# A change to a kernel

A Trainium2 kernel in raw Bass. Each change is traced through the code before it is run; then its result is given, and at the end why.

## The inputs

From the reference program:

~~~python
kernel_name = 'mk_recurrent_d1_jaxref_r4_e6d03b'
_drawn_inputs = setup_inputs
def setup_inputs(seed: int=0):
    np.random.seed(seed)
    _w = jnp.asarray
    def _L0_attn_setup():
        import jax, jax.numpy as jnp
        import numpy as np
        B, S, D = (8, 512, 256)
        key = jax.random.key(seed)
        k1, k2, k3, k4 = jax.random.split(key, 4)
        x = jax.random.normal(k1, (B, S, D), dtype=jnp.float32)
        W0 = jax.random.normal(k2, (D, D), dtype=jnp.float32) / jnp.sqrt(jnp.float32(D))
        Wkv = jax.random.normal(k3, (2 * D, D), dtype=jnp.float32) / jnp.sqrt(jnp.float32(D))
        bkv = jax.random.normal(k4, (2 * D,), dtype=jnp.float32) * 0.01
        eta = jnp.float32(0.1)
        return {'x': x, 'W0': W0, 'Wkv': Wkv, 'bkv': bkv, 'eta': eta}
    _L0_attn_in = _L0_attn_setup()
    def _L0_ffn_setup():
        import jax, jax.numpy as jnp
        import numpy as np
        HIDDEN = 256
        NUM_EXPERTS = 16
        TOP_K = 6
        EPS = 1e-10
        key = jax.random.key(seed)
        k1, k2, k3, k4 = jax.random.split(key, 4)
        tokens = jax.random.normal(k1, (4, 512, HIDDEN), dtype=jnp.float32)
        bound = 1.0 / np.sqrt(HIDDEN)
        router_w = jax.random.uniform(k2, (NUM_EXPERTS, HIDDEN), jnp.float32, -bound, bound)
        router_b = jax.random.uniform(k3, (NUM_EXPERTS,), jnp.float32, -bound, bound)
        expert_w = jax.random.normal(k4, (NUM_EXPERTS, HIDDEN, HIDDEN), dtype=jnp.float32) / np.sqrt(HIDDEN)
        return {'tokens': tokens, 'router_w': router_w, 'router_b': router_b, 'expert_w': expert_w}
    _L0_ffn_in = _L0_ffn_setup()
    _d = {'L0_attn_x': _L0_attn_in['x'], 'L0_attn_W0': _L0_attn_in['W0'], 'L0_attn_Wkv': _L0_attn_in['Wkv'], 'L0_attn_bkv': _L0_attn_in['bkv'], 'L0_attn_eta': _L0_attn_in['eta'], 'L0_ffn_router_w': _L0_ffn_in['router_w'], 'L0_ffn_router_b': _L0_ffn_in['router_b'], 'L0_ffn_expert_w': _L0_ffn_in['expert_w']}
    _x0 = _d['L0_attn_x']
    _d['L0_attn_x'] = jax.random.normal(jax.random.fold_in(jax.random.key(seed), 1), (8, 1024, 256), dtype=_x0.dtype)
    del _x0
    return _d
def setup_inputs(seed=0):
    import zlib
    import numpy as np
    out = dict(_drawn_inputs(seed))
    spreads = {}
    factors = {'L0_attn_bkv': 200.0}
    for name, (base, spread) in spreads.items():
        noise = np.random.default_rng([zlib.crc32(name.encode()), seed]).standard_normal(out[name].shape)
        drawn = base * np.exp(spread * noise) if base else spread * noise
        out[name] = jnp.asarray(drawn.astype(out[name].dtype))
    for name, factor in factors.items():
        out[name] = (out[name] * factor).astype(out[name].dtype)
    return out
~~~

## The kernel

This version passes the check below. Parts that the changes do not touch are left out, as marked.

~~~python
import concourse.bass as bass
from concourse import mybir
from contextlib import ExitStack
FP32 = mybir.dt.float32
FP16 = mybir.dt.float16
FP32R = mybir.dt.float32r
INT32 = mybir.dt.int32
ALU = mybir.AluOpType
ACT = mybir.ActivationFunctionType
AX = mybir.AxisListType
ALL_ADD = bass.bass_isa.ReduceOp.add
P = 128
BATCH, STEPS, D = 8, 1024, 256
CHUNK_STEPS = P // BATCH
CHUNKS = STEPS // CHUNK_STEPS
HALVES = D // P
EXPERTS, TOP_K = 16, 6
GROUPS = EXPERTS // 2
EXPERT_BANKS = 4
LN_EPS, EPS = 1e-5, 1e-10
# ... lines 21 to 27 stand in the diff
ACT_GROUPS = (1, 5)
DVE_GROUPS = tuple(g for g in range(GROUPS) if g not in ACT_GROUPS)
ZS = 2 * len(DVE_GROUPS)
PS = 2 * len(ACT_GROUPS)
MAGIC = 0x5F3759DF
EXPONENT = 0x7F800000
def program(nc, x_in, w0t_in, wvr_in, expert_in, b_in, rb_in, eta_in, out):
    ctx = ExitStack()
    with ctx:
# ... lines 37 to 40 left out
        def sem(name):
            return ctx.enter_context(nc.semaphore(name))
        x_all = sb("x_all", [P, CHUNKS, D])
        w_raw = sb("w_raw", [P, HALVES, EXPERTS, D])
        w_hi = sb("w_hi", [P, HALVES, EXPERTS, D], FP16)
        w_lo = sb("w_lo", [P, HALVES, EXPERTS, D], FP16)
        vr_raw = sb("vr_raw", [P, HALVES, VR])
        vr_hi = sb("vr_hi", [P, HALVES, VR], FP16)
        vr_lo = sb("vr_lo", [P, HALVES, VR], FP16)
        state = sb("state", [P, HALVES, D])
# ... lines 51 to 54 left out
        ident = sb("ident", [P, P])
# ... lines 56 to 58 left out
        squares_p = sb("squares_p", [P, 2 + W_LOTS])
        squares_all = sb("squares_all", [P, 2 + W_LOTS])
# ... lines 61 to 66 left out
        scale = sb("scale", [P, 2 + W_LOTS])
        unscale = sb("unscale", [P, 2 + W_LOTS])
        un_e = sb("un_e", [P, EXPERTS])
        q = sb("q", [P, 1])
        half_unq = sb("half_unq", [P, 1])
# ... lines 72 to 92 left out
        s3 = sb("s3", [P, P])
        s2 = sb("s2", [P, P])
        s1 = sb("s1", [P, P])
        s0 = sb("s0", [P, P])
# ... lines 97 to 102 left out
        state_hi = sb("state_hi", [P, HALVES, D], FP32R)
# ... lines 104 to 116 left out
        sel = sb("sel", [P, 2, EXPERTS])
# ... lines 118 to 123 left out
        factor = sb("factor", [P, 2, 1])
        gate = sb("gate", [P, 2, EXPERTS])
# ... lines 126 to 143 left out
        vr_loaded = sem("vr_loaded")
        w_loaded = [sem(f"w_loaded{n}") for n in range(W_LOTS)]
        stored = sem("stored")
        const_ready = sem("const_ready")
        mask_scaled = sem("mask_scaled")
        squares_ready = sem("squares_ready")
        all_ready = sem("all_ready")
        scale_ready = sem("scale_ready")
        hi_ready = sem("hi_ready")
        lo_ready = sem("lo_ready")
        setup_step = sem("setup_step")
        setup_pool = sem("setup_pool")
        state_ready = sem("state_ready")
        state_high = sem("state_high")
# ... lines 158 to 166 left out
        transposed = sem("transposed")
        xh_ready = sem("xh_ready")
        xt_ready = sem("xt_ready")
        xl_ready = sem("xl_ready")
# ... lines 171 to 176 stand in the diff
        p2_done = sem("p2_done")
        n2_ready = sem("n2_ready")
        p4_done = sem("p4_done")
        n4_ready = sem("n4_ready")
        p8_done = sem("p8_done")
        s3_ready = sem("s3_ready")
        s2_done = sem("s2_done")
        s2_ready = sem("s2_ready")
        s1_done = sem("s1_done")
        s1_ready = sem("s1_ready")
        s0_done = sem("s0_done")
        s0_ready = sem("s0_ready")
# ... lines 189 to 205 left out
        def past(k, n):
            return not isinstance(k, int) or k >= n
        def in_loop(eng, body):
            for k in range(FIRST):
                body(k, k % 2)
            with eng.Fori(0, (CHUNKS - FIRST - LAST) // 2) as pair:
                for r in range(2):
                    body(2 * pair + (FIRST + r), r)
            for k in range(CHUNKS - LAST, CHUNKS):
# ... lines 215 to 224 stand in the diff
            with sp.Fori(0, CHUNKS) as k:
                sp.wait_ge(out_ready, k + 1)
                sp.dma_start(out[:, k, :], x_all[:, k, :]).then_inc(stored, 16)
            sp.wait_ge(stored, 16 * CHUNKS)
        @block.gpsimd
        def _(pool):
            nc.gpsimd.memset(ident[:], 0.0).then_inc(setup_pool, 1)
# ... lines 232 to 234 left out
            nc.gpsimd.affine_select(out=ident[:], in_=ident[:], compare_op=ALU.not_equal, fill=1.0, base=0,
                                    pattern=[[-1, P]], channel_multiplier=1).then_inc(const_ready, 1)
            low3 = lower[:].rearrange("p (j r) -> p j r", r=BATCH)
            upp3 = upper[:].rearrange("p (j r) -> p j r", r=BATCH)
            nc.gpsimd.affine_select(out=low3, in_=low3, compare_op=ALU.is_ge, fill=0.0, base=-BATCH,
                                    pattern=[[-BATCH, CHUNK_STEPS], [0, BATCH]],
                                    channel_multiplier=1).then_inc(const_ready, 1)
            nc.gpsimd.affine_select(out=upp3, in_=upp3, compare_op=ALU.is_ge, fill=0.0, base=-1,
                                    pattern=[[BATCH, CHUNK_STEPS], [0, BATCH]],
                                    channel_multiplier=-1).then_inc(const_ready, 1)
            nc.gpsimd.memset(ones[:], 1.0).then_inc(const_ready, 1)
            nc.gpsimd.memset(neg_half[:], -0.5).then_inc(const_ready, 1)
            nc.gpsimd.memset(three_halves[:], 1.5).then_inc(const_ready, 1)
# ... lines 248 to 261 stand in the diff
                    nc.gpsimd.tensor_tensor(b, a, nvh[:, r, :], ALU.mult).then_inc(newton, 1)
                    pool.wait_ge(newton, base + (4 * n + 3))
                    nc.gpsimd.tensor_tensor(c, b, three_halves[:], ALU.add).then_inc(newton, 1)
                    pool.wait_ge(newton, base + (4 * n + 4))
                    if n == 2 and past(k, 2):
                        pool.wait_ge(xn_ready, k - 1)
                    nc.gpsimd.tensor_tensor(rs[n + 1][:, r, :], guess, c, ALU.mult).then_inc(newton, 1)
                    if n < 2:
# ... lines 270 to 282 stand in the diff
                pool.wait_ge(part_sum, 3 * (k + 1))
                pool.wait_ge(z_sum, 2 * k + 1)
                if past(k, 2):
                    pool.wait_ge(th_ready, k - 1)
                nc.gpsimd.tensor_tensor(z[:, r, :], zeo[:], parts[:], ALU.add).then_inc(z_sum, 1)
            def silu_of(k, r):
                pool.wait_ge(th_ready, k + 1)
                nc.gpsimd.tensor_tensor(zt[:], z[:, r, :], th[:, r, :], ALU.mult).then_inc(zt_ready, 1)
                pool.wait_ge(zt_ready, k + 1)
                if past(k, 2):
                    pool.wait_ge(sg_ready, k - 1)
                nc.gpsimd.tensor_tensor(silu2[:, r, :], z[:, r, :], zt[:], ALU.add).then_inc(silu_ready, 1)
            def low_rows(k, r):
                pool.wait_ge(rows_high, k + 1)
                nc.gpsimd.tensor_tensor(xn_lo[:], xn[:, r, :], xn_hi[:].bitcast(FP32),
                                        ALU.subtract).then_inc(rows_low, 1)
            def result(k, r):
                pool.wait_ge(sg_ready, k + 1)
                nc.gpsimd.tensor_tensor(x_all[:, k, :], sg[:, r, :], x_all[:, k, :],
# ... lines 302 to 307 stand in the diff
                pool.wait_ge(err_ready, k + 1)
                pool.wait_ge(v_ready, k + 1)
                if past(k, 2):
                    pool.wait_ge(sg_ready, k - 1)
                nc.gpsimd.tensor_tensor(y[:, r, :], err[:, r, :], v[:, r, :], ALU.add).then_inc(y_ready, 1)
                pool.wait_ge(part_step, PS * k + 2)
                if past(k, 1):
                    pool.wait_ge(part_sum, 3 * k)
                nc.gpsimd.tensor_tensor(psum01[:], part[:, r, 0, :], part[:, r, 1, :],
                                        ALU.add).then_inc(part_sum, 1)
                if past(k, 1):
                    result(k - 1, 1 - r)
                if exists(k + 3):
                    newton_steps(k + 3, 1 - r)
                pool.wait_ge(part_step, PS * k + 4)
                nc.gpsimd.tensor_tensor(psum23[:], part[:, r, 2, :], part[:, r, 3, :],
                                        ALU.add).then_inc(part_sum, 1)
                pool.wait_ge(part_sum, 3 * k + 2)
                if past(k, 1):
                    pool.wait_ge(z_sum, 2 * k)
                nc.gpsimd.tensor_tensor(parts[:], psum01[:], psum23[:], ALU.add).then_inc(part_sum, 1)
            in_loop(pool, body)
        @block.scalar
        def _(act):
            act.dma_start(vr_raw[:], wvr_in).then_inc(vr_loaded, 16)
            act.dma_start(state[:], w0t_in).then_inc(small_loaded, 16)
# ... lines 334 to 342 stand in the diff
                    act.wait_ge(group_done[EXPERT_BANKS - 1], 2 * (k - 1))
                nc.scalar.activation(xt_hi[:, r, :, :], t_bank[:, :, 0:P], ACT.Copy,
                                     scale=X_SCALE).then_inc(xh_ready, 1)
            def transposed_out(k):
                if past(k, 1):
                    act.wait_ge(gram_done, k)
                nc.scalar.activation(xt[:], t_bank[:, :, 0:P], ACT.Copy).then_inc(xt_ready, 1)
            def tx_out(k, r):
                act.wait_ge(tx_done, k + 1)
                if past(k, 1):
                    act.wait_ge(err_ready, k)
                nc.scalar.activation(tx_hi[:], mem_bank[:, 0:D].rearrange("p (h t) -> p h t", h=HALVES), ACT.Copy)
                nc.scalar.activation(neg_t1[:], mem_bank[:, D:D + 1], ACT.Copy, scale=-1.0).then_inc(tx_ready, 1)
            def high_rows(k, r):
                if past(k, 1):
# ... lines 358 to 364 left out
            def high_state(k):
                act.wait_ge(state_ready, k + 1)
                nc.scalar.activation(state_hi[:], state[:], ACT.Copy).then_inc(state_high, 1)
            def group(k, r, n):
                g = ACT_GROUPS[n]
                bank = g % EXPERT_BANKS
# ... lines 371 to 376 stand in the diff
                    e = 2 * g + j
                    nc.scalar.activation(part[:, r, 2 * n + j, :], e_bank[bank][:, j * D:(j + 1) * D], ACT.Copy,
                                         scale=gate[:, r, e:e + 1]).then_inc(part_step, 1)
            def squares(k):
                act.wait_ge(p2_done, k + 1)
                nc.scalar.activation(n2[:, 0:P - 16], inv_bank[:, 0, 0:P - 16], ACT.Copy)
                nc.scalar.activation(n2t[:, 16:P], inv_bank[:, 1, 16:P], ACT.Copy).then_inc(n2_ready, 1)
            def fourths(k):
                act.wait_ge(p4_done, k + 1)
                nc.scalar.activation(n4[:, 0:P - 32], inv_bank[:, 0, 0:P - 32], ACT.Copy)
                nc.scalar.activation(n4t[:, 64:P], inv_bank[:, 1, 64:P], ACT.Copy).then_inc(n4_ready, 1)
            def exponent(k, r):
                act.wait_ge(route, ROUTE * k + 3)
                nc.scalar.activation(ex[:, r, 0:EXPERTS], logit[:, r, :], ACT.Exp, bias=neg_max[:, r, :],
                                     accum_out=ex_sum[:, r, :]).then_inc(ex_ready, 1)
            def tanh_of(k, r):
                act.wait_ge(z_sum, 2 * (k + 1))
                if past(k, 2):
                    act.wait_ge(silu_ready, k - 1)
                nc.scalar.activation(th[:, r, :], z[:, r, :], ACT.Tanh, scale=0.5).then_inc(th_ready, 1)
            def lot_squares(n):
                act.wait_ge(w_loaded[n], 16)
                lot = slice(n * LOT, (n + 1) * LOT)
                nc.scalar.activation(w_lo[:, :, lot, :].rearrange("p h e d -> p h (e d)"),
# ... lines 401 to 407 stand in the diff
                                     scale=scale[:, 2 + n:3 + n]).then_inc(hi_ready, 1)
            act.wait_ge(vr_loaded, 16)
            nc.scalar.activation(vr_lo[:, :, 0:D], vr_raw[:, :, 0:D], ACT.Square,
# ... lines 411 to 430 stand in the diff
                tx_out(k, r)
                if exists(k + 1):
# ... lines 433 to 443 stand in the diff
                if exists(k + 1):
                    squares(k + 1)
                    exponent(k + 1, 1 - r)
                high_state(k)
                if exists(k + 1):
                    fourths(k + 1)
                group(k, r, 1)
            in_loop(act, body)
            last = CHUNKS - 1
            tanh_of(last, last % 2)
        @block.vector
        def _(dve):
            def stats_waits(k):
                dve.wait_ge(x_loaded, 16 if isinstance(k, int) and k < HEAD else 16 * (k - (HEAD - 2)))
            def stats_first(k, r):
                nc.vector.bn_stats(stats[:, r, :], x_all[:, k, :]).then_inc(stat_step, 1)
            def stats_second_waits(k):
                if past(k, 2):
# ... lines 462 to 465 left out
            def guess_of(k, r):
                base = STAT * k
                dve.wait_ge(stat_step, base + 2)
                nc.vector.tensor_scalar(vare[:, r, :], mv[:, r, 1:2], LN_EPS, None, ALU.add).then_inc(stat_step, 1)
# ... lines 470 to 473 left out
                nc.vector.tensor_scalar(rs[0][:, r, :].bitcast(INT32), half_bits[:, r, :], -1.0, float(MAGIC),
                                        ALU.mult, ALU.add).then_inc(stat_step, 1)
            def stats_of(k, r):
                stats_waits(k)
                stats_first(k, r)
                stats_second_waits(k)
                stats_second(k, r)
                guess_of(k, r)
            def normalize(k, r):
                dve.wait_ge(newton, NEWTON * (k + 1))
                if past(k, 2):
                    dve.wait_ge(grad_done, k - 1)
                nc.vector.tensor_scalar(xn[:, r, :], x_all[:, k, :], mv[:, r, 0:1], rs[3][:, r, :],
                                        ALU.subtract, ALU.mult).then_inc(xn_ready, 1)
            steps = [0]
            def link(ins):
                steps[0] += 1
# ... lines 491 to 497 stand in the diff
                                             ALU.logical_shift_right))
                link(nc.vector.tensor_scalar(shifted[:, c], halved[:, c], float(129 << 22), None, ALU.add))
                link(nc.vector.tensor_scalar(power[:, c].bitcast(INT32), shifted[:, c], EXPONENT, None,
                                             ALU.bitwise_and))
                link(nc.vector.reciprocal(rpower[:, c], power[:, c]))
                link(nc.vector.tensor_scalar(unscale[:, c], power[:, c], 1.0 / (W_TOP * X_SCALE), None, ALU.mult))
                nc.vector.tensor_scalar(scale[:, c], rpower[:, c], W_TOP, None, ALU.mult).then_inc(scale_ready, 1)
            def lot_low(n):
                lot = slice(n * LOT, (n + 1) * LOT)
                dve.wait_ge(hi_ready, 3 + n)
                nc.vector.scalar_tensor_tensor(
                    out=w_lo[:, :, lot, :].rearrange("p h e d -> p h (e d)"),
                    in0=w_raw[:, :, lot, :].rearrange("p h e d -> p h (e d)"), scalar=scale[:, 2 + n:3 + n],
                    in1=w_hi[:, :, lot, :].rearrange("p h e d -> p h (e d)"), op0=ALU.mult,
                    op1=ALU.subtract).then_inc(lo_ready, 1)
            def low_parts(k, r):
                dve.wait_ge(xh_ready, k + 1)
                if past(k, 1):
                    dve.wait_ge(group_done[EXPERT_BANKS - 1], 2 * (k - 1)) if past(k, 2) else None
                dve.wait_ge(xt_ready, k + 1)
                nc.vector.scalar_tensor_tensor(out=xt_lo[:, r, :, :], in0=t_bank[:, :, 0:P], scalar=X_SCALE,
                                               in1=xt_hi[:, r, :, :], op0=ALU.mult,
                                               op1=ALU.subtract).then_inc(xl_ready, 1)
            def gram_out(k):
                dve.wait_ge(gram_done, k + 1)
                nc.vector.tensor_tensor(n1[:], inv_bank[:, 0, :], lower[:], ALU.mult)
                nc.vector.tensor_tensor(n1t[:], inv_bank[:, 0, :], upper[:], ALU.mult).then_inc(n1_ready, 1)
# ... lines 525 to 539 left out
            def top_gates(k, r):
                base = ROUTE * k
                nc.vector.max(top_e[:, r, :], ex[:, r, 0:EXPERTS]).then_inc(route, 1)
                dve.wait_ge(route, base + 4)
                nc.vector.memset(top_e[:, r, TOP_K:8], -1.0).then_inc(route, 1)
                dve.wait_ge(route, base + 5)
                nc.vector.tensor_scalar(ex_eps[:, r, :], ex_sum[:, r, :], EPS, None, ALU.mult).then_inc(route, 1)
                nc.vector.match_replace(rest[:, r, :], top_e[:, r, :], ex[:, r, :], 0.0).then_inc(route, 1)
                dve.wait_ge(route, base + 7)
                nc.vector.scalar_tensor_tensor(out=sel[:, r, :], in0=ex[:, r, 0:EXPERTS], scalar=1.0,
                                               in1=rest[:, r, 0:EXPERTS], op0=ALU.mult, op1=ALU.subtract,
                                               accum_out=sel_sum[:, r, :]).then_inc(route, 1)
            def gates_norm(k, r):
                base = ROUTE * k
                dve.wait_ge(route, base + 8)
                nc.vector.tensor_tensor(denom[:, r, :], ex_eps[:, r, :], sel_sum[:, r, :], ALU.add).then_inc(route, 1)
                dve.wait_ge(route, base + 9)
                nc.vector.reciprocal(rdenom[:, r, :], denom[:, r, :]).then_inc(route, 1)
                dve.wait_ge(route, base + 10)
                nc.vector.tensor_scalar(acc[:, r, :], sel_sum[:, r, :], rdenom[:, r, :], EPS, ALU.mult,
                                        ALU.max).then_inc(route, 1)
                nc.vector.tensor_scalar(eps_term[:, r, :], sel_sum[:, r, :], rdenom[:, r, :], EPS, ALU.mult,
                                        ALU.mult).then_inc(route, 1)
            def gates_scaled(k, r):
                base = ROUTE * k
                dve.wait_ge(route, base + 11)
                nc.vector.reciprocal(racc[:, r, :], acc[:, r, :]).then_inc(route, 1)
                dve.wait_ge(route, base + 13)
                nc.vector.tensor_tensor(factor[:, r, :], rdenom[:, r, :], racc[:, r, :], ALU.mult).then_inc(route, 1)
# ... lines 569 to 576 stand in the diff
            def add_product(k, done, dst, src, first, op, ready):
                dve.wait_ge(done, k + 1)
                nc.vector.tensor_tensor(dst[:, first:P], src[:, first:P], inv_bank[:, 0, first:P], op).then_inc(ready, 1)
            def low_tx(k):
                dve.wait_ge(tx_ready, k + 1)
                nc.vector.tensor_tensor(tx_lo[:], mem_bank[:, 0:D].rearrange("p (h t) -> p h t", h=HALVES),
                                        tx_hi[:].bitcast(FP32), ALU.subtract).then_inc(tx_low, 1)
            def low_err(k, r):
                dve.wait_ge(err_high, k + 1)
                nc.vector.tensor_tensor(err_lo[:], err[:, r, :], err_hi[:].bitcast(FP32),
                                        ALU.subtract).then_inc(err_low, 1)
            def low_state(k):
                dve.wait_ge(state_high, k + 1)
                nc.vector.tensor_tensor(state_lo[:], state[:], state_hi[:].bitcast(FP32),
                                        ALU.subtract).then_inc(state_low, 1)
            def err_out(k, r):
                dve.wait_ge(err_done, k + 1)
                dve.wait_ge(tx_ready, k + 1)
                if past(k, 2):
                    dve.wait_ge(y_ready, k - 1)
                nc.vector.scalar_tensor_tensor(out=err[:, r, :], in0=b_row[:], scalar=neg_t1[:], in1=mem_bank[:, 0:D],
                                               op0=ALU.mult, op1=ALU.add).then_inc(err_ready, 1)
            def update(k):
                dve.wait_ge(grad_done, k + 1)
                flat = state[:].rearrange("p h e -> p (h e)")
                nc.vector.scalar_tensor_tensor(out=flat, in0=mem_bank[:], scalar=neg_c[:], in1=flat,
                                               op0=ALU.mult, op1=ALU.add).then_inc(state_ready, 1)
            def group(k, r, n):
                g = DVE_GROUPS[n]
                bank = g % EXPERT_BANKS
                base = ZS * k
# ... lines 608 to 613 stand in the diff
                    e = 2 * g + j
                    src = e_bank[bank][:, j * D:(j + 1) * D]
                    if n == 0:
                        nc.vector.tensor_scalar(zacc[:, r, j, :], src, gate[:, r, e:e + 1],
                                                None if j else eps_term[:, r, :], ALU.mult,
                                                ALU.bypass if j else ALU.add).then_inc(z_step, 1)
                    else:
                        dve.wait_ge(z_step, base + (2 * n + j - 1))
                        nc.vector.scalar_tensor_tensor(out=zacc[:, r, j, :], in0=src, scalar=gate[:, r, e:e + 1],
                                                       in1=zacc[:, r, j, :], op0=ALU.mult,
                                                       op1=ALU.add).then_inc(z_step, 1)
            def gated(k, r):
                dve.wait_ge(silu_ready, k + 1)
                dve.wait_ge(y_ready, k + 1)
                if past(k, 2):
                    dve.wait_ge(out_ready, k - 1)
                nc.vector.scalar_tensor_tensor(out=sg[:, r, :], in0=silu2[:, r, :], scalar=half_unq[:],
# ... lines 631 to 684 stand in the diff
                if nxt:
                    logits_out(k + 1, 1 - r)
                low_err(k, r)
                if nxt:
                    top_logit_waits(k + 1)
                    gram_out(k + 1)
                    top_logit(k + 1, 1 - r)
                if nnn:
# ... lines 693 to 699 stand in the diff
                    guess_of(k + 3, 1 - r)
                group(k, r, 1)
# ... lines 702 to 708 stand in the diff
                group(k, r, 2)
                if nn:
                    normalize(k + 2, r)
                if nxt:
# ... lines 713 to 719 stand in the diff
                    add_product(k + 1, s1_done, s1, s2, 16, ALU.add, s1_ready)
                    gates_norm(k + 1, 1 - r)
                group(k, r, 4)
                if nxt:
                    add_product(k + 1, s0_done, s0, s1, 8, ALU.subtract, s0_ready)
                    gates_scaled(k + 1, 1 - r)
                group(k, r, 5)
# ... lines 727 to 730 left out
            nc.vector.tensor_tensor(zeo[:], zacc[:, r, 0, :], zacc[:, r, 1, :], ALU.add).then_inc(z_sum, 1)
            dve.wait_ge(part_sum, 3 * (k + 1))
            dve.wait_ge(z_sum, 2 * k + 1)
            nc.vector.tensor_tensor(z[:, r, :], zeo[:], parts[:], ALU.add).then_inc(z_sum, 1)
            dve.wait_ge(th_ready, k + 1)
            dve.wait_ge(z_sum, 2 * k + 2)
            nc.vector.scalar_tensor_tensor(out=silu2[:, r, :], in0=th[:, r, :], scalar=1.0, in1=z[:, r, :],
                                           op0=ALU.add, op1=ALU.mult).then_inc(silu_ready, 1)
# ... lines 739 to 741 left out
            nc.vector.tensor_tensor(x_all[:, k, :], sg[:, r, :], x_all[:, k, :], ALU.add).then_inc(out_ready, 1)
        @block.tensor
        def _(pe):
            def transposes(k, r):
# ... lines 746 to 748 left out
                for h in range(HALVES):
                    last = nc.tensor.transpose(t_bank[:, h, 0:P], xn[:, r, h * P:(h + 1) * P], ident[:])
                last.then_inc(transposed, 1)
            def split_product(dst, r, hi, lo):
# ... lines 753 to 755 left out
                for h in range(HALVES):
                    last = nc.tensor.matmul(dst, xt_lo[:, r, h, :], hi(h), start=False, stop=(h == HALVES - 1))
# ... lines 758 to 764 left out
            def gram(k):
                pe.wait_ge(xt_ready, k + 1)
                for h in range(HALVES):
                    last = nc.tensor.matmul(inv_bank[:, 0, :], xt[:, h, :], xt[:, h, :], start=(h == 0),
                                            stop=(h == HALVES - 1))
                last.then_inc(gram_done, 1)
            def squares(k):
                pe.wait_ge(n1_ready, k + 1)
                nc.tensor.matmul(inv_bank[:, 0, 0:P - 16], n1t[:], n1[:, 0:P - 16], start=True, stop=True)
                nc.tensor.matmul(inv_bank[:, 1, 16:P], n1[:], n1t[:, 16:P], start=True, stop=True).then_inc(p2_done, 1)
            def fourths(k):
                pe.wait_ge(n2_ready, k + 1)
                nc.tensor.matmul(inv_bank[:, 0, 0:P - 32], n2t[:], n2[:, 0:P - 32], start=True, stop=True)
                nc.tensor.matmul(inv_bank[:, 1, 64:P], n2[:], n2t[:, 64:P], start=True, stop=True).then_inc(p4_done, 1)
# ... lines 779 to 793 left out
            def errors(k):
# ... lines 795 to 799 left out
                for h in range(HALVES):
                    nc.tensor.matmul(dst, tx_hi[:, h, :], state_hi[:, h, :], start=(h == 0), stop=False)
                    nc.tensor.matmul(dst, tx_hi[:, h, :], state_lo[:, h, :], start=False, stop=False)
                    last = nc.tensor.matmul(dst, tx_lo[:, h, :], state_hi[:, h, :], start=False,
                                            stop=(h == HALVES - 1))
                last.then_inc(err_done, 1)
            def gradient(k):
# ... lines 807 to 810 left out
                for h in range(HALVES):
                    dst, rows = mem_bank[:, h * D:(h + 1) * D], slice(h * P, (h + 1) * P)
                    nc.tensor.matmul(dst, xn_hi[:, rows], err_hi[:], start=True, stop=False)
                    nc.tensor.matmul(dst, xn_hi[:, rows], err_lo[:], start=False, stop=False)
                    last = nc.tensor.matmul(dst, xn_lo[:, rows], err_hi[:], start=False, stop=True)
                last.then_inc(grad_done, 1)
            def experts(k, r, g):
                bank = g % EXPERT_BANKS
                if isinstance(k, int) and k == 0 and g < EXPERT_BANKS:
# ... lines 820 to 824 left out
                    n = DVE_GROUPS.index((g - EXPERT_BANKS) % GROUPS)
                    pe.wait_ge(z_step, ZS * (k if g >= EXPERT_BANKS else k - 1) + 2 * (n + 1))
                if isinstance(k, int) and k == 0:
                    pe.wait_ge(hi_ready, 3 + 2 * g // LOT)
# ... lines 829 to 841 stand in the diff
            product(0, s2_ready, n2, s2, 16, s1_done)
            product(0, s1_ready, n1, s1, 8, s0_done)
            def body(k, r):
# ... lines 845 to 850 left out
                if more:
                    values_and_logits(k + 1, 1 - r)
                    gram(k + 1)
                experts(k, r, 1)
                gradient(k)
                if more:
                    squares(k + 1)
                experts(k, r, 2)
                if more:
                    fourths(k + 1)
# ... lines 861 to 864 left out
                if more:
                    product(k + 1, s3_ready, n4, s3, 32, s2_done)
# ... lines 867 to 902 left out
~~~

## The check

Each version is built for the chip and then run in the instruction-level simulator with its race detector on. The run must end, and the outputs must be finite and agree with the reference within bounds. A version can fail by a data race, a semaphore race, a deadlock, NaN or inf, wrong values, a read of memory that it has not written, or a refusal by the build. The simulator fills memory that was never written with NaN and refuses most reads of bytes that still belong to an earlier tile.

## Change 1, to the kernel above

~~~diff
--- before.py
+++ after.py
@@ -21,7 +21,8 @@
 VR = D + EXPERTS
 X_SCALE = 256.0
 W_TOP = 16384.0
-W_LOTS = 4
+W_LOTS = 8
+FIRST_LOTS = 2
 LOT = EXPERTS // W_LOTS
 HEAD = 3
 FIRST, LAST = 2, 4
@@ -171,6 +172,7 @@
         vr_done = sem("vr_done")
         v_ready = sem("v_ready")
         route = sem("route")
+        first_gates_ready = sem("first_gates_ready")
         ex_ready = sem("ex_ready")
         gram_done = sem("gram_done")
         n1_ready = sem("n1_ready")
@@ -215,10 +217,16 @@
                 body(k, k % 2)
         def exists(k):
             return not isinstance(k, int) or k < CHUNKS
+        def load_lot(eng, n):
+            lot = slice(n * LOT, (n + 1) * LOT)
+            eng.dma_start(w_raw[:, :, lot, :], expert_in[:, :, lot, :]).then_inc(w_loaded[n], 16)
         block = ctx.enter_context(nc.Block())
         @block.sync
         def _(sp):
             sp.dma_start(x_all[:, 0:HEAD, :], x_in[:, 0:HEAD, :]).then_inc(x_loaded, 16)
+            sp.wait_ge(vr_loaded, 16)
+            for n in range(FIRST_LOTS, W_LOTS):
+                load_lot(sp, n)
             with sp.Fori(HEAD, CHUNKS) as k:
                 sp.wait_ge(x_loaded, 16 * (k - (HEAD - 1)))
                 sp.dma_start(x_all[:, k, :], x_in[:, k, :]).then_inc(x_loaded, 16)
@@ -248,14 +256,17 @@
             nc.gpsimd.memset(ex[:], -1.0).then_inc(const_ready, 1)
             for t in (n2, n2t, n4, n4t):
                 nc.gpsimd.memset(t[:], 0.0).then_inc(const_ready, 1)
-            pool.wait_ge(const_ready, 1)
-            for t in (s3, s2, s1, s0):
-                nc.gpsimd.tensor_copy(t[:], ident[:]).then_inc(const_ready, 1)
+            def all_squares(first, last):
+                pool.wait_ge(squares_ready, last)
+                nc.gpsimd.partition_all_reduce(squares_all[:, first:last], squares_p[:, first:last], P,
+                                               ALL_ADD).then_inc(all_ready, 1)
             def newton_steps(k, r):
                 pool.wait_ge(stat_step, STAT * (k + 1))
                 base = NEWTON * k
                 nc.gpsimd.tensor_tensor(nvh[:, r, :], vare[:, r, :], neg_half[:], ALU.mult).then_inc(newton, 1)
                 for n in range(3):
+                    if isinstance(k, int) and k == 0 and n == 2:
+                        all_squares(0, 2)
                     guess, a, b, c = rs[n][:, r, :], nt_a[:, r, n:n + 1], nt_b[:, r, n:n + 1], nt_c[:, r, n:n + 1]
                     nc.gpsimd.tensor_tensor(a, guess, guess, ALU.mult).then_inc(newton, 1)
                     pool.wait_ge(newton, base + (4 * n + 2))
@@ -270,13 +281,14 @@
                         pool.wait_ge(newton, base + (4 * n + 5))
             pool.wait_ge(const_ready, 7)
             newton_steps(0, 0)
+            pool.wait_ge(const_ready, 1)
+            for t in (s3, s2, s1, s0):
+                nc.gpsimd.tensor_copy(t[:], ident[:]).then_inc(const_ready, 1)
+            all_squares(2, 4)
             newton_steps(1, 1)
-            for n in range(2 + W_LOTS):
-                pool.wait_ge(squares_ready, n + 1)
-                nc.gpsimd.partition_all_reduce(squares_all[:, n:n + 1], squares_p[:, n:n + 1], P,
-                                               ALL_ADD).then_inc(all_ready, 1)
-                if n == 2:
-                    newton_steps(2, 0)
+            all_squares(4, 6)
+            newton_steps(2, 0)
+            all_squares(6, 8)
             def z_total(k, r):
                 pool.wait_ge(z_step, ZS * (k + 1))
                 nc.gpsimd.tensor_tensor(zeo[:], zacc[:, r, 0, :], zacc[:, r, 1, :], ALU.add).then_inc(z_sum, 1)
@@ -302,6 +314,8 @@
                                         ALU.add).then_inc(out_ready, 1)
             def body(k, r):
                 low_rows(k, r)
+                if not past(k, 1):
+                    all_squares(8, 10)
                 if past(k, 1):
                     z_total(k - 1, 1 - r)
                     silu_of(k - 1, 1 - r)
@@ -334,9 +348,8 @@
             act.dma_start(b_row[:], b_in.broadcast_to([P, D])).then_inc(small_loaded, 16)
             act.dma_start(rb_row[:], rb_in.broadcast_to([P, EXPERTS])).then_inc(small_loaded, 16)
             act.dma_start(eta[:], eta_in.broadcast_to([P, 1])).then_inc(small_loaded, 16)
-            for n in range(W_LOTS):
-                act.dma_start(w_raw[:, :, n * LOT:(n + 1) * LOT, :],
-                              expert_in[:, :, n * LOT:(n + 1) * LOT, :]).then_inc(w_loaded[n], 16)
+            for n in range(FIRST_LOTS):
+                load_lot(act, n)
             def high_parts(k, r):
                 act.wait_ge(transposed, k + 1)
                 if past(k, 2):
@@ -371,6 +384,8 @@
                 act.wait_ge(group_done[bank], 2 * k + (g // EXPERT_BANKS + 1))
                 if n == 0:
                     act.wait_ge(route, ROUTE * (k + 1))
+                    if not past(k, 1):
+                        act.wait_ge(first_gates_ready, 1)
                     if past(k, 2):
                         act.wait_ge(part_sum, 3 * (k - 1))
                 for j in range(2):
@@ -401,7 +416,7 @@
                                      w_raw[:, :, lot, :].rearrange("p h e d -> p h (e d)"), ACT.Square,
                                      accum_out=squares_p[:, 2 + n:3 + n]).then_inc(squares_ready, 1)
             def lot_high(n):
-                act.wait_ge(scale_ready, 2)
+                act.wait_ge(scale_ready, 2 + n // 2)
                 lot = slice(n * LOT, (n + 1) * LOT)
                 nc.scalar.activation(w_hi[:, :, lot, :].rearrange("p h e d -> p h (e d)"),
                                      w_raw[:, :, lot, :].rearrange("p h e d -> p h (e d)"), ACT.Copy,
@@ -411,20 +426,24 @@
                                  accum_out=squares_p[:, 0:1]).then_inc(squares_ready, 1)
             nc.scalar.activation(vr_lo[:, :, D:VR], vr_raw[:, :, D:VR], ACT.Square,
                                  accum_out=squares_p[:, 1:2]).then_inc(squares_ready, 1)
-            lot_squares(0)
             act.wait_ge(scale_ready, 1)
             nc.scalar.activation(vr_hi[:, :, 0:D], vr_raw[:, :, 0:D], ACT.Copy, scale=scale[:, 0:1]).then_inc(hi_ready, 1)
             nc.scalar.activation(vr_hi[:, :, D:VR], vr_raw[:, :, D:VR], ACT.Copy,
                                  scale=scale[:, 1:2]).then_inc(hi_ready, 1)
-            act.wait_ge(const_ready, 15)
             high_parts(0, 0)
             transposed_out(0)
-            for n in range(1, W_LOTS):
-                lot_squares(n)
+            lot_squares(0)
+            lot_squares(1)
+            act.wait_ge(const_ready, 11)
             squares(0)
+            lot_squares(2)
+            fourths(0)
             exponent(0, 0)
-            fourths(0)
             lot_high(0)
+            lot_squares(3)
+            lot_high(1)
+            lot_squares(4)
+            lot_squares(5)
             def body(k, r):
                 if exists(k + 1):
                     high_parts(k + 1, 1 - r)
@@ -433,11 +452,16 @@
                     transposed_out(k + 1)
                 high_rows(k, r)
                 if not past(k, 1):
-                    lot_high(1)
+                    lot_high(2)
+                    lot_squares(6)
                 high_err(k, r)
                 if not past(k, 1):
-                    lot_high(2)
+                    lot_squares(7)
                     lot_high(3)
+                    lot_high(4)
+                    lot_high(5)
+                    lot_high(6)
+                    lot_high(7)
                 if past(k, 1):
                     tanh_of(k - 1, 1 - r)
                 group(k, r, 0)
@@ -491,7 +515,7 @@
                 ins.then_inc(setup_step, 1)
                 dve.wait_ge(setup_step, steps[0])
             def scales_of(first, last):
-                dve.wait_ge(all_ready, last)
+                dve.wait_ge(all_ready, last // 2)
                 c = slice(first, last)
                 link(nc.vector.tensor_scalar(clamped[:, c], squares_all[:, c], 2.0 ** -40, None, ALU.max))
                 link(nc.vector.tensor_scalar(halved[:, c], clamped[:, c].bitcast(INT32), 1, None,
@@ -569,8 +593,16 @@
                 dve.wait_ge(route, base + 14)
                 if past(k, 2):
                     dve.wait_ge(part_step, PS * (k - 1))
-                nc.vector.scalar_tensor_tensor(out=gate[:, r, :], in0=sel[:, r, :], scalar=factor[:, r, :],
-                                               in1=un_e[:], op0=ALU.mult, op1=ALU.mult).then_inc(route, 1)
+                if past(k, 1):
+                    nc.vector.scalar_tensor_tensor(out=gate[:, r, :], in0=sel[:, r, :], scalar=factor[:, r, :],
+                                                   in1=un_e[:], op0=ALU.mult, op1=ALU.mult).then_inc(route, 1)
+                else:
+                    nc.vector.tensor_scalar(gate[:, r, :], sel[:, r, :], factor[:, r, :], None,
+                                            ALU.mult).then_inc(route, 1)
+            def first_gates():
+                link(nc.vector.tensor_copy(un_e[:].rearrange("p (n e) -> p n e", e=LOT),
+                                           unscale[:, 2:2 + W_LOTS].unsqueeze(2).broadcast_to([P, W_LOTS, LOT])))
+                nc.vector.tensor_tensor(gate[:, 0, :], gate[:, 0, :], un_e[:], ALU.mult).then_inc(first_gates_ready, 1)
             def identity_plus_eighth(k):
                 dve.wait_ge(p8_done, k + 1)
                 nc.vector.tensor_tensor(s3[:, 64:P], inv_bank[:, 0, 64:P], ident[:, 64:P], ALU.add).then_inc(s3_ready, 1)
@@ -608,6 +640,8 @@
                 dve.wait_ge(group_done[bank], 2 * k + (g // EXPERT_BANKS + 1))
                 if n == 0:
                     dve.wait_ge(route, ROUTE * (k + 1))
+                    if not past(k, 1):
+                        dve.wait_ge(first_gates_ready, 1)
                     if past(k, 2):
                         dve.wait_ge(z_sum, 2 * (k - 1))
                 for j in range(2):
@@ -631,54 +665,60 @@
                                                in1=y[:, r, :], op0=ALU.mult, op1=ALU.mult).then_inc(sg_ready, 1)
             for k in range(2):
                 stats_of(k, k)
-            for k in range(2):
-                normalize(k, k)
-            stats_of(2, 0)
             dve.wait_ge(small_loaded, 64)
             link(nc.vector.tensor_scalar(neg_c[:], eta[:], -2.0 / (BATCH * D), None, ALU.mult))
             dve.wait_ge(const_ready, 3)
             link(nc.vector.tensor_scalar(c_pos[:], neg_c[:], -1.0, None, ALU.mult))
+            scales_of(0, 2)
+            normalize(0, 0)
+            dve.wait_ge(scale_ready, 1)
+            link(nc.vector.tensor_scalar(q[:], scale[:, 0:1], X_SCALE, None, ALU.mult))
+            nc.vector.tensor_scalar(half_unq[:], unscale[:, 0:1], 0.5, None, ALU.mult)
             nc.vector.tensor_scalar(lower[:], lower[:], c_pos[:], None, ALU.mult).then_inc(mask_scaled, 1)
             nc.vector.tensor_scalar(upper[:], upper[:], c_pos[:], None, ALU.mult).then_inc(mask_scaled, 1)
-            dve.wait_ge(vr_loaded, 16)
-            link(nc.vector.tensor_tensor(state[:], state[:], vr_raw[:, :, 0:D], ALU.subtract))
-            scales_of(0, 2)
             for n, c in ((0, slice(0, D)), (1, slice(D, VR))):
                 dve.wait_ge(hi_ready, n + 1)
                 nc.vector.scalar_tensor_tensor(out=vr_lo[:, :, c], in0=vr_raw[:, :, c], scalar=scale[:, n:n + 1],
                                                in1=vr_hi[:, :, c], op0=ALU.mult, op1=ALU.subtract).then_inc(lo_ready, 1)
-            link(nc.vector.tensor_scalar(q[:], scale[:, 0:1], X_SCALE, None, ALU.mult))
-            nc.vector.tensor_scalar(half_unq[:], unscale[:, 0:1], 0.5, None, ALU.mult)
+            low_parts(0, 0)
             nc.vector.tensor_scalar(b_row[:], b_row[:], q[:], None, ALU.mult).then_inc(setup_step, 1)
             steps[0] += 1
-            link(nc.vector.tensor_scalar(state[:], state[:], q[:], None, ALU.mult))
-            nc.vector.tensor_copy(state_hi[:], state[:]).then_inc(state_high, 1)
-            low_state(0)
+            b_scaled = steps[0]
             dve.wait_ge(mask_scaled, 2)
-            dve.wait_ge(const_ready, 15)
-            low_parts(0, 0)
+            gram_out(0)
+            link(nc.vector.tensor_tensor(state[:], state[:], vr_raw[:, :, 0:D], ALU.subtract))
+            dve.wait_ge(setup_step, b_scaled)
             logits_out(0, 0)
             top_logit_waits(0)
-            gram_out(0)
+            link(nc.vector.tensor_scalar(state[:], state[:], q[:], None, ALU.mult))
             top_logit(0, 0)
-            scales_of(2, 2 + W_LOTS)
-            link(nc.vector.tensor_copy(un_e[:].rearrange("p (n e) -> p n e", e=LOT),
-                                       unscale[:, 2:2 + W_LOTS].unsqueeze(2).broadcast_to([P, W_LOTS, LOT])))
+            nc.vector.tensor_copy(state_hi[:], state[:]).then_inc(state_high, 1)
+            scales_of(2, 4)
+            low_state(0)
             dve.wait_ge(ex_ready, 1)
+            dve.wait_ge(const_ready, 15)
+            identity_plus_eighth(0)
             top_gates(0, 0)
-            identity_plus_eighth(0)
+            normalize(1, 1)
+            add_product(0, s2_done, s2, s3, 32, ALU.add, s2_ready)
+            lot_low(0)
+            add_product(0, s1_done, s1, s2, 16, ALU.add, s1_ready)
             gates_norm(0, 0)
-            add_product(0, s2_done, s2, s3, 32, ALU.add, s2_ready)
+            stats_of(2, 0)
+            scales_of(4, 6)
+            add_product(0, s0_done, s0, s1, 8, ALU.subtract, s0_ready)
+            lot_low(1)
             gates_scaled(0, 0)
-            add_product(0, s1_done, s1, s2, 16, ALU.add, s1_ready)
-            lot_low(0)
-            add_product(0, s0_done, s0, s1, 8, ALU.subtract, s0_ready)
+            scales_of(6, 8)
             def body(k, r):
                 nxt, nn, nnn = exists(k + 1), exists(k + 2), exists(k + 3)
                 low_tx(k)
                 if nxt:
                     low_parts(k + 1, 1 - r)
-                group(k, r, 0)
+                if past(k, 1):
+                    group(k, r, 0)
+                else:
+                    lot_low(2)
                 err_out(k, r)
                 if nnn:
                     stats_waits(k + 3)
@@ -693,7 +733,10 @@
                     stats_first(k + 3, 1 - r)
                     stats_second_waits(k + 3)
                 if not past(k, 1):
-                    lot_low(1)
+                    lot_low(3)
+                    scales_of(8, 10)
+                    first_gates()
+                    group(k, r, 0)
                 update(k)
                 if nnn:
                     stats_second(k + 3, 1 - r)
@@ -702,7 +745,7 @@
                 if past(k, 1):
                     gated(k - 1, 1 - r)
                 else:
-                    lot_low(2)
+                    lot_low(4)
                 low_state(k + 1)
                 if nxt:
                     identity_plus_eighth(k + 1)
@@ -713,7 +756,9 @@
                     add_product(k + 1, s2_done, s2, s3, 32, ALU.add, s2_ready)
                     dve.wait_ge(ex_ready, k + 2)
                 if not past(k, 1):
-                    lot_low(3)
+                    lot_low(5)
+                    lot_low(6)
+                    lot_low(7)
                 group(k, r, 3)
                 if nxt:
                     top_gates(k + 1, 1 - r)
@@ -829,13 +874,13 @@
                     pe.wait_ge(lo_ready, 3 + 2 * g // LOT)
                 split_product(e_bank[bank][:], r, lambda h: w_hi[:, h, 2 * g:2 * g + 2, :],
                               lambda h: w_lo[:, h, 2 * g:2 * g + 2, :]).then_inc(group_done[bank], 1)
-            pe.wait_ge(const_ready, 15)
+            pe.wait_ge(const_ready, 1)
             transposes(0, 0)
+            gram(0)
+            squares(0)
             pe.wait_ge(hi_ready, 2)
             pe.wait_ge(lo_ready, 2)
             values_and_logits(0, 0)
-            gram(0)
-            squares(0)
             fourths(0)
             eighth(0)
             product(0, s3_ready, n4, s3, 32, s2_done)
~~~

### Trace

1. The hunks, in order.
- Constants: `W_LOTS` 8, so `LOT` is 2; new `FIRST_LOTS` 2. `scale`, `unscale`, `squares_p` and `squares_all` become 10 columns wide.
- New semaphore `first_gates_ready`; `w_loaded` becomes 8 semaphores.
- `load_lot`; SP loads lots 2..7 after `vr_loaded`, ACT loads lots 0 and 1.
- Pool: `all_squares` reduces two columns at a time; the s3..s0 copies move behind `newton_steps(0, 0)`; `all_squares(8, 10)` goes into body 0.
- ACT: `lot_high` waits `2 + n // 2`; setup is reordered; `const_ready` 15 becomes 11; `group` waits `first_gates_ready` at k=0.
- DVE: `scales_of` waits `last // 2`; the k=0 gate is made without `un_e`, then `first_gates`; setup and body 0 are reordered; the `vr_loaded` wait is removed.
- PE: first wait is `const_ready` 1; `gram(0)` and `squares(0)` come before the values.

2. Do the reduction counts agree? `squares_ready` counts 2 for vr, then one per lot, which ACT issues in order 0..7. The pairs (0,2), (2,4), (4,6), (6,8), (8,10) wait for 2, 4, 6, 8, 10, and `all_ready` ends at 5. `scales_of` waits 1, 2, 3, 4, 5. `scale_ready` 2 covers columns 2 and 3, lots 0 and 1. `lot_high(n)` waits 2,2,3,3,4,4,5,5, each exactly its lot's pair.

3. Lots against expert groups. PE waits `hi_ready, 3 + 2 * g // LOT` = 3+g, and the same for `lo_ready`. Group g reads experts 2g and 2g+1, which is lot g. ACT issues `lot_high` in order 0..7 after two vr increments; DVE issues `lot_low` in order 0..7, each waiting `hi_ready` 3+n. The square scratch in `w_lo` is written by ACT before its own `lot_high(n)`, so `lot_low(n)` overwrites it in order.

4. Is `const_ready` still sound? ident 1, lower 2, upper 3, ones, neg_half, three_halves 4 to 6, ex 7, four n buffers 11, s copies 15. Transposes need ident only: 1 suffices. ACT writes n2, n4 and ex after 11. PE reads the zeroed parts of n2 and n4 after `n2_ready` and `n4_ready`, which ACT raises after its wait for 11. DVE waits for 15 before `identity_plus_eighth(0)`, the first access to s3; s2, s1 and s0 come later on DVE. PE's reads of s3 follow `s3_ready`. Whatever reads `ones` is not printed; PE reaches body 0 behind that chain in any case.

5. DVE reads `vr_raw` without its `vr_loaded` wait. The first read is in the `vr_lo` product, after `hi_ready` 1; ACT raised that behind `act.wait_ge(vr_loaded, 16)`. The state subtraction comes later still. State itself is covered by `small_loaded` 64, from four DMAs. The order is transitive and holds.

6. Setup as a possible deadlock. DVE does stats 0 and 1, the constants, then `scales_of(0, 2)`. Pool runs Newton 0 up to n=2 and reduces after `squares_ready` 2, which ACT reaches with `vr_loaded` alone. Pool then finishes Newton, so `normalize(0, 0)` proceeds. PE transposes; ACT, already past `scale_ready` 1, copies `xh` and `xt`; DVE runs `vr_lo` and `low_parts`. PE's gram waits `xt_ready`, its squares wait `n1_ready` from `gram_out(0)`, issued after `lo_ready` 2. Nothing in that chain waits on the later values matmul.

7. Second half of setup. ACT does squares of lots 0 and 1, `squares(0)`, lot 2, `fourths(0)`, `exponent(0, 0)`. Route 3 comes from `top_logit(0, 0)`, which DVE issues before `scales_of(2, 4)`. Pool reduces (2,4) after `squares_ready` 4, already reached before ACT's exponent. `lot_high(0)` needs `scale_ready` 2, which DVE gives before it waits `ex_ready` 1. `normalize(1, 1)` needs Newton 1, issued by Pool right after (2,4). `stats_of(2, 0)` precedes `scales_of(4, 6)`; (4,6) needs `squares_ready` 6, reached at `lot_squares(3)`. `lot_low(1)` needs `hi_ready` 4, next on ACT. Newton 2 needs stats 2, already issued; (6,8) needs 8, from `lot_squares(4)` and `(5)` before ACT's body. No cycle.

8. Same-engine DVE reads in setup. `q` reads `scale` after `dve.wait_ge(scale_ready, 1)`; `unscale` was written through `link`. Scaled `b_row` is counted in `steps[0]`, and the next `link` waits past `b_scaled`. State is linked twice before `state_hi`; `low_state(0)` waits `state_high` 1. `stats_of(2, 0)` overwrites slot 0 only after `normalize(0, 0)` waited for all of Newton 0.

9. Body 0, the tightest part. ACT: `high_rows`, `lot_high(2)` (`scale_ready` 3, from setup), `lot_squares(6)`, `high_err(0)`, `lot_squares(7)`. DVE: `lot_low(2)` needs `hi_ready` 5, which comes before `high_err`; then `err_out` feeds `high_err`. Pool does `low_rows(0)` and reduces (8,10) after `squares_ready` 10. DVE's `lot_low(3)` needs `lot_high(3)`, which waits `scale_ready` 3; `scales_of(8, 10)` then raises 5, freeing `lot_high(6)` and `(7)`. `low_rows` precedes the reduction, so the gradient is not held by it.

10. Is the gate of k=0 raced? `gates_scaled(0, 0)` writes `gate[:, 0, :]` and brings route to 15. `first_gates` rewrites it behind many `link` waits on the same FIFO engine, hence after completion. ACT's and DVE's first groups both wait `first_gates_ready` 1, and later groups follow on the same queues. Shapes: `un_e` as [P,8,2] from `unscale[:, 2:10]` broadcast. `gates_scaled(1, 1)` reads `un_e` later. Inside the Fori, `past` is true, so k=0 code is not repeated there.

11. Group 0 on DVE now follows group 0..1 on PE; do PE banks block? For k=0 and g<4 no bank release is printed as a need from z_step. `experts` 2 needs `lo_ready` 5, 3 needs 6, both given before `update(0)`. Group 4 needs `z_step` 2 and `lo_ready` 7, given by `lot_low(4)` before `identity_plus_eighth(1)`. Group 5 needs `lot_low(5)`, issued after DVE's `s2_done` wait for k=1. A cycle would exist if PE issued group 5 before `product(k + 1, s3_ready, ...)`. Lines 861 to 864 are left out; groups 3 and 4 and `eighth` would fill them, so group 5 probably lies after. This cannot be closed from the print.

12. DMA and PSUM. Each lot has its own semaphore, as the Trainium skill's DMA page advises for transfers in flight. SP's x loads follow without new dependence. `t_bank` is read by ACT twice and then by DVE after `xt_ready`; `inv_bank` passes through `gram_done`, `n1_ready`, `p2_done`, `n2_ready` one engine at a time.

13. Weighing: no fault found in the printed lines. The riskiest new access is the in-place gate write in `first_gates`, closed by the two `first_gates_ready` waits; the residual risk is PE's unseen order around group 5. The forecast is a pass.

Verdict before the run: it passes the check (chance of passing: 85 in 100).

### Result

The version passed the check.

## Why change 1 passed

A near version failed with a data race:

~~~text
RaceCondition: Single-core race (core 0)
READ(scale) without proper synchronization with prior op WRITE(scale) which is DVE instruction #19, but this READ is only synchronized with DVE instructions through #18.
Prior Instruction I-1067 : DVE TensorScalarPtr wait:S[setup_step]>=8 out=[dt.float32@scale_set:[[10, 128], [1, 2]]] in=[dt.float32@rpower_set:[[10, 128], [1, 2]], 16384] op0=AluOpType.mult reverse0=False op1=AluOpType.bypass reverse1=False apply_transpose=False is_tensor_scalar_addr=False is_scalar_tensor_tensor=False is_tensor_tensor_scan=False negate_second_output=False  update:S[scale_ready]++1
[cut]
~~~

From that version to this one (the hunks that bear on the fault; 6 others are left out):

~~~diff
--- before.py
+++ after.py
@@ -659,4 +672,5 @@
             scales_of(0, 2)
             normalize(0, 0)
+            dve.wait_ge(scale_ready, 1)
             link(nc.vector.tensor_scalar(q[:], scale[:, 0:1], X_SCALE, None, ALU.mult))
             nc.vector.tensor_scalar(half_unq[:], unscale[:, 0:1], 0.5, None, ALU.mult)
~~~

The weakest place is the moved `link(nc.vector.tensor_scalar(q[:], scale[:, 0:1], X_SCALE, None, ALU.mult))`. The last instruction of `scales_of(0, 2)` writes `scale` with `.then_inc(scale_ready, 1)`, outside `link`, and no `setup_step` wait stands between it and `q`'s read. In the kernel before the change, `q` came after the loop with `dve.wait_ge(hi_ready, n + 1)`. ACT raises `hi_ready` only past its own `act.wait_ge(scale_ready, 1)`, which ordered the read. The change moves `q` above that loop, and `dve.wait_ge(scale_ready, 1)` takes over.

The near version lacks that line. Its message names the write: output of 2 columns with a row step of 10, `wait:S[setup_step]>=8`, update of `scale_ready`. The count fits: 2 links for `neg_c` and `c_pos`, plus 6 in `scales_of(0, 2)`. The read is synchronized through #18 while the write is #19. The reader is not named; it is likely `q`, since `normalize` between them does not touch `scale`.

The deciding rule is in the message and in the Trainium skill's VectorE page: program order on that engine does not make a read after write safe. The 6 other hunks between the two versions are not printed, so nothing is said of them here.

On a chip. No chip run of this version is shown, and a pass in the simulator leaves that open.

The trace in hindsight. Step 8 decided it, by quoting `dve.wait_ge(scale_ready, 1)` before `q` reads `scale`. Step 13 ranks the in-place gate write as the riskiest access, whereas the near run failed on `scale`. Step 12 is false in one clause: SP's x loads do gain a dependence, since they now follow `sp.wait_ge(vr_loaded, 16)` on SP; it is harmless, because ACT starts that load first, without any wait. The recount agrees: `all_ready` ends at 5, `lot_high` waits 2,2,3,3,4,4,5,5, group g needs 3+g, and route reaches 15. Step 11 left open whether PE issues group 5 after `product(k + 1, s3_ready, n4, s3, 32, s2_done)`, resting on lines left out; the pass settles that no such cycle blocks the run.

To carry over. When a VectorE read is moved ahead of a wait that ordered it only through another engine, find the wait that now covers its producer, especially where that producer increments a different semaphore from the surrounding chain.
